# A change to a kernel

A Trainium2 kernel in raw Bass. Each change is traced through the code before it is run; then its result is given, and at the end why.

## The inputs

From the reference program:

~~~python
kernel_name = 'mk_conv_seq_d2_conv_nhwc768_r4_f8eabc'
~~~

The reference program's inputs, by name, type and shape:

~~~text
x: float32 [8, 16, 16, 192]
L0_conv_qkv_w: float32 [192, 576]
L0_conv_qkv_b: float32 [576]
L0_conv_proj_w: float32 [192, 192]
L0_conv_proj_b: float32 [192]
L0_conv_rel_pos_h: float32 [27, 16]
L0_conv_rel_pos_w: float32 [27, 16]
L0_conv_norm1_w: float32 [192]
L0_conv_norm1_b: float32 [192]
L0_conv_norm2_w: float32 [192]
L0_conv_norm2_b: float32 [192]
L0_conv_fc1_w: float32 [192, 768]
L0_conv_fc1_b: float32 [768]
L0_conv_fc2_w: float32 [768, 192]
L0_conv_fc2_b: float32 [192]
L1_conv_ln1_g: float32 [192]
L1_conv_ln1_b: float32 [192]
L1_conv_w_qkv: float32 [192, 576]
L1_conv_b_qkv: float32 [576]
L1_conv_w_proj: float32 [192, 192]
L1_conv_b_proj: float32 [192]
L1_conv_rel_pos_h: float32 [27, 16]
L1_conv_rel_pos_w: float32 [27, 16]
L1_conv_ln2_g: float32 [192]
L1_conv_ln2_b: float32 [192]
L1_conv_w_fc1: float32 [192, 768]
L1_conv_b_fc1: float32 [768]
L1_conv_w_fc2: float32 [768, 192]
L1_conv_b_fc2: float32 [192]
~~~

## The kernel

This version passes the check below. Parts that the changes do not touch are left out, as marked.

~~~python
from contextlib import ExitStack
import concourse.bass as bass
from concourse import mybir
F32 = mybir.dt.float32
F32R = mybir.dt.float32r
ALU = mybir.AluOpType
ACT = mybir.ActivationFunctionType
AX = mybir.AxisListType.X
P = 128
IMAGES, SIDE, D = 8, 16, 192
TOK = SIDE * SIDE
TILES = TOK // P
HEADS = 12
HD = D // HEADS
WS = 14
EDGE = SIDE - WS
MLP = 4 * D
MC = MLP // P
LO = D - P
QKV = 3 * D
WCOLS = 2 * D + 2 * P
GH = HEADS // 2
GF = GH * HD
GR = GH * WS
VW = HD + 1
NSEG = 3
NEG = -1.0e30
SETUP_DVE = 2 * 3
STACK_SETUP = 2 * (TILES + 1)
ZEROED = 2 + 2 + 2
COLS = 4 + 4 + MC + 2
V_LOADS = 16 * 2 * 3
W_LOADS = 16 * 2 * 5
STACK_ON_DVE = [h in (9, 10) for h in range(HEADS)]
EPS = (1e-5, 1e-6)
R_QLO, R_RHI, R_RLO, R_MASK, R_MAX = 2 * HD, 3 * HD, 3 * HD + 2 * WS, 3 * HD + 4 * WS, 3 * HD + 4 * WS + 4
KROWS = 3 * HD
LAYER_IN = ["qkv_w", "qkv_b", "proj_w", "proj_b", "fc1_w", "fc2_w", "fc2_b"]
CONSTS = ["ident", "key_rows", "query_mask", "pad_mask", "head_mask"]
def build(nc, x, layers, const, out):
    x_t = x.rearrange("b h w d -> (b h w) d").rearrange("(t p) d -> p t d", p=P)
    out_t = out.rearrange("b h w d -> (b h w) d").rearrange("(t p) d -> p t d", p=P)
    with ExitStack() as ctx:
        def sb(name, shape, dt=F32):
            return ctx.enter_context(nc.sbuf_tensor(name, shape, dt))
        def sem(name):
            return ctx.enter_context(nc.semaphore(name))
        X = sb("X", [P, IMAGES * TILES, D])
        ident = sb("ident", [P, P])
        key_rows = sb("key_rows", [P, TOK])
        query_mask = sb("query_mask", [P, TILES, 4])
        pad_mask = sb("pad_mask", [P, NSEG, TILES * HEADS])
        head_mask = sb("head_mask", [GF, GH])
        minus_half = sb("minus_half", [P, TILES])
        wqkv_in = sb("wqkv_in", [P, 2, WCOLS])
        w1_in = sb("w1_in", [P, 2, MLP])
        wqkv_hi, wqkv_lo = sb("wqkv_hi", [P, 2, WCOLS], F32R), sb("wqkv_lo", [P, 2, WCOLS], F32R)
        w1_hi, w1_lo = sb("w1_hi", [P, 2, MLP], F32R), sb("w1_lo", [P, 2, MLP], F32R)
        wp, w2, qkvb, pb, b2, columns, n1, n2, b1, rel, rel_heads, kb, kb_blocks = ([] for _ in range(13))
        for L in range(2):
            wp.append(sb(f"wp{L}", [P, 2, D]))
            w2.append(sb(f"w2{L}", [P, MC, D]))
            qkvb.append(sb(f"qkvb{L}", [P, QKV]))
            pb.append(sb(f"pb{L}", [P, D]))
            b2.append(sb(f"b2{L}", [P, D]))
            columns.append(sb(f"columns{L}", [P, COLS]))
            n1.append(columns[L][:, 0:4].rearrange("p (c w) -> p c w", c=2))
            n2.append(columns[L][:, 4:8].rearrange("p (c w) -> p c w", c=2))
            b1.append(columns[L][:, 8:8 + MC])
            rel.append(sb(f"rel{L}", [GF, 2, 2 * WS - 1]))
            rel_heads.append(sb(f"rel_heads{L}", [GF, 2, 2 * WS - 1, GH]))
            kb.append(columns[L][0:GF, 8 + MC:COLS])
            kb_blocks.append(sb(f"kb_blocks{L}", [GF, 2, GH]))
        norm_s = [sb(f"norm_s{i}", [P, TILES, 6]) for i in range(2)]
        norm_mv = [sb(f"norm_mv{i}", [P, TILES, 2]) for i in range(2)]
        norm_var = [sb(f"norm_var{i}", [P, TILES]) for i in range(2)]
# ... lines 77 to 84 left out
        RW = 2 * HEADS * WS + HEADS
# ... lines 86 to 91 left out
        v_ones = [sb(f"v_ones{i}", [P, TILES, HEADS, VW]) for i in range(2)]
# ... lines 93 to 99 left out
        row_max = sb("row_max", [P, HEADS, TILES])
        top = sb("top", [P, TILES, HEADS])
        neg_top = sb("neg_top", [P, TILES, 2, HEADS], F32R)
        neg_top_t = sb("neg_top_t", [2 * HEADS, TOK], F32R)
        pad_sum = sb("pad_sum", [P, TILES, HEADS])
        pad_out = sb("pad_out", [P, TILES, HEADS, HD])
        NP = 2
        probs = [sb(f"probs{i}", [P, 2, TOK]) for i in range(NP)]
        den = sb("den", [P, TILES, HEADS])
        att = sb("att", [P, TILES, D])
        att_t = sb("att_t", [P, 2, TOK])
        hid = sb("hid", [P, MC, TOK])
        def bank(name):
            return ctx.enter_context(nc.psum_tensor(name, [P, 512], F32))
        FB = bank("front")
        TB, QB = bank("stack_transposes"), bank("by_query")
        KB = [bank(f"by_key{i}") for i in range(2)]
        VB = bank("times_v")
        BB = [bank(f"back{i}") for i in range(2)]
        def fc1_psum(m):
            return BB[(1, 0, 1)[m // 2]][:, (m % 2) * TOK:(m % 2 + 1) * TOK]
        s_x0, s_x, s_const = sem("x0_loaded"), sem("x_loaded"), sem("const_loaded")
        s_vec, s_w, s_wx, s_wy = sem("vectors_loaded"), sem("weights_loaded"), sem("wqkv_loaded"), sem("w1_loaded")
        s_zero = sem("buffers_zeroed")
        s_setup, s_stack0 = sem("vectors_ready"), sem("stack_constants_ready")
        s_kb = sem("k_bias_scaled")
        s_wxs, s_wxh, s_wxl = sem("wqkv_scaled"), sem("wqkv_hi_done"), sem("wqkv_lo_done")
# ... lines 127 to 142 left out
        s_v = sem("v_copied")
        s_pmax, s_psub, s_pexp = sem("pad_segment_max"), sem("pad_shifted"), sem("pad_exp")
        s_psum, s_pcomb, s_pmask, s_pqb, s_ptop = (sem(n) for n in (
            "pad_segment_sum", "pad_combined", "pad_masked", "pad_with_q_bias", "pad_top"))
        s_tr = sem("stacks_transposed")
        s_sta, s_std = sem("stacks_ready_by_act"), sem("stacks_ready_by_dve")
        s_s, s_smax = sem("scores_by_query"), sem("row_max")
        s_top, s_nhi, s_nlo = sem("top"), sem("neg_top_hi"), sem("neg_top_lo")
        s_nt, s_nto, s_nd = sem("neg_top_transposed"), sem("neg_top_t_ready"), sem("neg_top_stacked")
        s_padhalf = sem("pad_sum_of_two")
        s_wsub, s_wexp, s_wmul, s_padsum, s_padout = (sem(n) for n in (
            "pad_weight_arg", "pad_weight_exp", "pad_weight", "pad_sum", "pad_out"))
        s_st, s_ex, s_av = sem("scores_by_key"), sem("probs"), sem("prob_times_v")
        s_n1, s_n2, s_att = sem("att_sums"), sem("att_reciprocal"), sem("att_normalised")
        s_at, s_ato, s_pr = sem("att_transposed"), sem("att_t_ready"), sem("projection")
        s_xb, s_xa, s_xb2 = sem("x_plus_proj_bias"), sem("x_after_attention"), sem("x_plus_fc2_bias")
        s_f1, s_ge, s_f2, s_xm = sem("fc1"), sem("gelu"), sem("fc2"), sem("x_after_mlp")
        s_out = sem("out_stored")
        def settle(eng, n):
            if not isinstance(n, int):
                eng.nop(nofuse=True)
        def x_slot(n0, n):
            return X[:, bass.ds((n - n0) * TILES, TILES), :] if not isinstance(n, int) \
                else X[:, (n - n0) * TILES:(n - n0 + 1) * TILES, :]
        def run(eng, *steps):
            def iteration(i, items):
                for slot in range(HEADS):
                    for step in steps:
                        for d in items:
                            n, L, par = i(d)
                            step(n, L, par, slot - HEADS * d)
            def static(i):
                items = [d for d in (-2, -1, 0, 1) if 0 <= i + d < 2 * IMAGES]
                iteration(lambda d: (i + d, (i + d) // IMAGES, (i + d) % 2), items)
            for i in range(-1, 3):
                static(i)
            for L in range(2):
                first = IMAGES * L + 3
                with eng.Fori(0, (IMAGES - 4) // 2, 1) as j:
                    for odd in range(2):
                        iteration(lambda d: (j * 2 + (first + odd + d), L, (first + odd + d) % 2), (-2, -1, 0, 1))
                for i in range(first + IMAGES - 4, first + IMAGES if L == 0 else 2 * IMAGES + 2):
                    static(i)
        def peeled(n):
            return isinstance(n, int)
        def from_second(n):
            return not peeled(n) or n >= 2
        block = ctx.enter_context(nc.Block())
        @block.sync
        def _(sp):
            def load_wqkv(L):
                w = layers[L]["qkv_w"]
                sp.dma_start(wqkv_in[:, 0, 0:QKV], w[0:P, :]).then_inc(s_wx, 16)
                sp.dma_start(wqkv_in[0:LO, 1, 0:QKV], w[P:D, :]).then_inc(s_wx, 16)
                sp.dma_start(wqkv_in[LO:P, 1, 0:QKV], w[P:D, :]).then_inc(s_wx, 16)
            def load_w1(L):
                w = layers[L]["fc1_w"]
                sp.dma_start(w1_in[:, 0, :], w[0:P, :]).then_inc(s_wy, 16)
                sp.dma_start(w1_in[0:LO, 1, :], w[P:D, :]).then_inc(s_wy, 16)
                sp.dma_start(w1_in[LO:P, 1, :], w[P:D, :]).then_inc(s_wy, 16)
            sp.dma_start(x_slot(0, 0), x_t[:, 0:TILES, :]).then_inc(s_x0, 16)
            load_wqkv(0)
            for name, tile in zip(CONSTS, (ident, key_rows, query_mask, pad_mask, head_mask)):
                sp.dma_start(tile[:], const[name]).then_inc(s_const, 16)
            for L in range(2):
                p = layers[L]
                sp.dma_start(qkvb[L][:, :], p["qkv_b"].unsqueeze(0).broadcast_to([P, QKV])).then_inc(s_vec, 16)
                sp.dma_start(rel[L][:, :, :], p["rel"]).then_inc(s_vec, 16)
                sp.dma_start(columns[L][:, :], p["columns"]).then_inc(s_vec, 16)
            sp.dma_start(X[:, TILES:, :], x_t[:, TILES:, :]).then_inc(s_x, 16)
            load_w1(0)
            for L in range(2):
                p = layers[L]
                for tile, name in ((pb[L], "proj_b"), (b2[L], "fc2_b")):
                    sp.dma_start(tile[:, :], p[name].unsqueeze(0).broadcast_to([P, D])).then_inc(s_w, 16)
                sp.dma_start(wp[L][:, 0, :], p["proj_w"][0:P, :]).then_inc(s_w, 16)
                sp.dma_start(wp[L][0:LO, 1, :], p["proj_w"][P:D, :]).then_inc(s_w, 16)
                sp.dma_start(w2[L][:, :, :], p["fc2_w"].rearrange("(m f) n -> f m n", f=P)).then_inc(s_w, 16)
            sp.wait_ge(s_wxl, 1)
            sp.wait_ge(s_wxh, 1)
            load_wqkv(1)
            def stack_neg_top(n, L, par, t):
                if t == 13:
                    sp.wait_ge(s_nto, n + 1)
                    settle(sp, n)
                    sp.wait_ge(s_s, HEADS * (n + 1))
                    settle(sp, n)
                    for part in range(2):
                        sp.dma_start(q_stack[par][R_MAX + part:R_MAX + part + 1, :, :].bitcast(F32),
                                     neg_top_t[part * HEADS:(part + 1) * HEADS, :].bitcast(F32)).then_inc(s_nd, 16)
            def store(n, L, par, t):
                if t == 35 and peeled(n) and n == 0:
                    sp.wait_ge(s_wyl, 1)
                    sp.wait_ge(s_wyh, 1)
                    load_w1(1)
                if t == 35 and L == 1:
                    sp.wait_ge(s_xm, n + 1)
                    settle(sp, n)
                    dst = out_t[:, bass.ds((n - IMAGES) * TILES, TILES), :] if not peeled(n) \
                        else out_t[:, (n - IMAGES) * TILES:(n - IMAGES + 1) * TILES, :]
                    sp.dma_start(dst, x_slot(IMAGES, n)).then_inc(s_out, 16)
            run(sp, stack_neg_top, store)
            sp.wait_ge(s_out, 16 * IMAGES)
        @block.gpsimd
        def _(pool):
            pool.memset(wqkv_in[:, :, QKV:WCOLS], 0.0).then_inc(s_zero, 1)
            pool.memset(minus_half[:, :], -0.5).then_inc(s_zero, 1)
            for par in range(2):
                pool.memset(v_ones[par][:, :, :, HD:VW], 1.0).then_inc(s_zero, 1)
            pool.wait_ge(s_zero, ZEROED)
            pool.wait_ge(s_const, 16 * len(CONSTS))
            def constant_rows(par):
                for a in range(TILES):
                    pool.tensor_copy(q_stack_tok[par][:, a, :, R_MASK:R_MASK + 4],
                                     query_mask[:, a, :].unsqueeze(1).broadcast_to([P, HEADS, 4])).then_inc(s_stack0, 1)
                pool.tensor_copy(k_stack[par][:, :, :],
                                 key_rows[:, :].unsqueeze(1).broadcast_to([P, HEADS, TOK])).then_inc(s_stack0, 1)
            def rstd(i, n):
                pool.wait_ge(n_var[i], n + 1)
                pool.wait_ge(n_hat[i], n)
                settle(pool, n)
                pool.tensor_tensor(norm_rstd[i][:, :], norm_var[i][:, :], minus_half[:, :],
                                   ALU.pow).then_inc(n_rstd[i], 1)
            def add_bias(L, n, bias, done):
                xs = x_slot(IMAGES * L, n)
                pool.tensor_tensor(xs, xs, bias[:, :].unsqueeze(1).broadcast_to([P, TILES, D]),
                                   ALU.add).then_inc(done, 1)
            def split_weights(L):
                pool.wait_ge(s_wx, 48 * (L + 1))
                pool.tensor_scalar(wqkv_in[:, :, D:2 * D], wqkv_in[:, :, D:2 * D], HD ** -0.5, None,
                                   ALU.mult).then_inc(s_wxs, 1)
                pool.wait_ge(s_wxs, L + 1)
                pool.wait_ge(s_qkv, 3 * IMAGES * L)
                pool.tensor_copy(wqkv_hi[:, :, :], wqkv_in[:, :, :]).then_inc(s_wxh, 1)
                pool.wait_ge(s_wxh, L + 1)
                pool.tensor_tensor(wqkv_lo[:, :, :], wqkv_in[:, :, :], wqkv_hi[:, :, :].bitcast(F32),
                                   ALU.subtract).then_inc(s_wxl, 1)
            def split_w1(L):
                pool.wait_ge(s_wy, 48 * (L + 1))
                pool.wait_ge(s_f1, MC * IMAGES * L)
                pool.tensor_copy(w1_hi[:, :, :], w1_in[:, :, :]).then_inc(s_wyh, 1)
                pool.wait_ge(s_wyh, L + 1)
                pool.tensor_tensor(w1_lo[:, :, :], w1_in[:, :, :], w1_hi[:, :, :].bitcast(F32),
                                   ALU.subtract).then_inc(s_wyl, 1)
            def biases_and_pads(n, L, par, t):
# ... lines 288 to 307 left out
                            last = pool.tensor_tensor(dst[:, :, lo:hi], src[:, :, lo:hi],
                                                      m.broadcast_to([P, 2 * HEADS, hi - lo]), ALU.subtract)
                    last.then_inc(s_psub, 1)
                if t == 2:
                    pool.wait_ge(s_qkvo, 3 * (n + 1))
                    if from_second(n):
                        pool.wait_ge(s_av, HEADS * (n - 1))
                    settle(pool, n)
                    pool.tensor_copy(v_ones[par][:, :, :, 0:HD],
                                     v_new[:, :, :].rearrange("p a (h c) -> p a h c", c=HD)).then_inc(s_v, 1)
                if t == 9:
                    pool.wait_ge(s_psum, n + 1)
                    pool.wait_ge(s_wsub, n)
# ... lines 321 to 374 left out
            def roots(n, L, par, t):
                if t == -12:
                    rstd(0, n)
                if t == 29:
                    rstd(1, n)
            run(pool, biases_and_pads, roots)
        @block.scalar
        def _(act):
            act.wait_ge(s_wxs, 1)
            act.wait_ge(s_zero, ZEROED)
            act.activation(wqkv_hi[:, :, :], wqkv_in[:, :, :], ACT.Copy).then_inc(s_wxh, 1)
            def affine(i, n, L, bank):
                act.wait_ge(n_tr[i], n + 1)
                act.wait_ge(n_hi[i], n)
                act.wait_ge(n_lo[i], n)
                act.wait_ge(s_vec, V_LOADS)
                norm = (n1, n2)[i][L]
                for c in range(2):
                    last = act.activation(xn[i][:, c, :], bank[:, c * TOK:(c + 1) * TOK], ACT.Identity,
                                          bias=norm[:, c, 1:2], scale=norm[:, c, 0:1])
                last.then_inc(n_aff[i], 1)
            def exps(n, L, par, t):
                h = t - 14
                if 0 <= h < HEADS:
                    act.wait_ge(s_st, HEADS * n + h + 1)
                    if not (peeled(n) and n == 0) or h >= NP:
                        act.wait_ge(s_av, HEADS * n + h - NP + 1)
                    act.activation(probs[h % NP][:, :, :], KB[h % 2][:, :].rearrange("p (k t) -> p k t", k=2),
                                   ACT.Exp).then_inc(s_ex, 1)
            def rel_out(w, n):
                act.wait_ge(s_rel, 2 * n + w + 1)
                act.wait_ge(s_rt, TILES * n)
                act.activation(rel_t[:, w, :, :].rearrange("p g (r c) -> p g r c", c=SIDE),
                               FB[0:GR, :].rearrange("p (g r c) -> p g r c" if w == 0 else "p (g c r) -> p g r c",
                                                     g=2, r=SIDE), ACT.Copy).then_inc(s_relo, 1)
            def chain(n, L, par, t):
                if t == -10:
                    affine(0, n, L, FB)
                if t == -5:
# ... lines 414 to 416 left out
                    act.activation(q_t[:, :, :], FB[0:GF, :].rearrange("p (g t) -> p g t", g=2),
                                   ACT.Copy).then_inc(s_qto, 1)
                if t == -4:
                    rel_out(0, n)
# ... lines 421 to 444 left out
            def stacks(n, L, par, t):
                if 0 <= t < HEADS and not STACK_ON_DVE[t]:
                    h = t
                    act.wait_ge(s_tr, HEADS * n + h + 1)
                    act.wait_ge(s_stack0, STACK_SETUP)
                    if from_second(n):
                        act.wait_ge(s_st, HEADS * (n - 2) + h + 1)
                    act.activation(q_stack[par][:, h, :], TB[:, 0:TOK], ACT.Copy)
                    act.activation(k_stack[par][0:KROWS, h, :], TB[0:KROWS, TOK:2 * TOK],
                                   ACT.Copy).then_inc(s_sta, 1)
            def neg_top_out(n, L, par, t):
                if t == 13:
                    act.wait_ge(s_nt, n + 1)
                    act.wait_ge(s_nd, 32 * n)
                    act.activation(neg_top_t[:, :], BB[1][0:2 * HEADS, 0:TOK], ACT.Copy).then_inc(s_nto, 1)
            def chain_end(n, L, par, t):
                if t == -4:
                    rel_out(1, n)
                if t == 30:
                    affine(1, n, L, BB[0])
            def gelus(n, L, par, t):
                if t == 32:
                    for m in range(MC):
                        act.wait_ge(s_f1, MC * n + 2 * (m // 2) + 2)
                        act.wait_ge(s_f2, TILES * n)
                        act.activation(hid[:, m, :], fc1_psum(m), ACT.Gelu,
                                       bias=b1[L][:, m:m + 1]).then_inc(s_ge, 1)
            run(act, neg_top_out, exps, chain, stacks, chain_end, gelus)
        @block.vector
        def _(dve):
            for par in range(2):
                dve.memset(q_stack_tok[par][:, :, :, :].bitcast(F32), 0.0).then_inc(s_zero, 1)
            dve.wait_ge(s_wx, 48)
            dve.tensor_scalar(wqkv_in[:, :, D:2 * D], wqkv_in[:, :, D:2 * D], HD ** -0.5, None,
                              ALU.mult).then_inc(s_wxs, 1)
            def setup_vectors():
                dve.wait_ge(s_vec, V_LOADS)
                dve.wait_ge(s_const, 16 * len(CONSTS))
                for l in range(2):
                    dve.tensor_scalar(qkvb[l][:, D:2 * D], qkvb[l][:, D:2 * D], HD ** -0.5, None,
# ... lines 485 to 512 left out
            def norm_hat(i, n, L):
                xs = x_slot(IMAGES * L, n)
                dve.wait_ge(n_rstd[i], n + 1)
                dve.wait_ge(n_tr[i], n)
                for a in range(TILES):
                    mean, r = norm_mv[i][:, a, 0:1], norm_rstd[i][:, a:a + 1]
                    dve.tensor_scalar(xhat[i][:, a, 0:P], xs[:, a, 0:P], mean, r, ALU.subtract, ALU.mult)
                    last = dve.tensor_scalar(
                        xhat[i][:, a, P:2 * P].rearrange("p (t f) -> p t f", t=2),
                        xs[:, a, P:D].unsqueeze(1).broadcast_to([P, 2, LO]), mean, r, ALU.subtract, ALU.mult)
                last.then_inc(n_hat[i], 1)
            def split_norm(i, n):
                dve.wait_ge(n_aff[i], n + 1)
                dve.wait_ge(s_qkv if i == 0 else s_f1, (3 if i == 0 else MC) * n)
                dve.tensor_copy(xn_hi[i][:, :, :], xn[i][:, :, :]).then_inc(n_hi[i], 1)
                dve.wait_ge(n_hi[i], n + 1)
                dve.tensor_tensor(xn_lo[i][:, :], xn[i][:, 0, :], xn_hi[i][:, 0, :].bitcast(F32), ALU.subtract)
                dve.tensor_tensor(xn_hi[i][LO:P, 1, :], xn[i][LO:P, 1, :], xn_hi[i][LO:P, 1, :].bitcast(F32),
                                  ALU.subtract).then_inc(n_lo[i], 1)
            def split_rel(n, par, a):
                dve.wait_ge(s_rto, TILES * n + a + 1)
                rows = q_stack_tok[par][:, a, :, R_RHI:R_RLO].rearrange("p h (w k) -> p w h k", w=2)
                low = q_stack_tok[par][:, a, :, R_RLO:R_MASK].rearrange("p h (w k) -> p w h k", w=2)
                src = rel_tok[:, a, 0:2 * HEADS * WS].rearrange("p (w h k) -> p w h k", w=2, k=WS)
                dve.tensor_copy(rows, src).then_inc(s_rhi, 1)
                dve.wait_ge(s_rhi, TILES * n + a + 1)
                dve.tensor_tensor(low, src, rows.bitcast(F32), ALU.subtract).then_inc(s_rlo, 1)
            def chain(n, L, par, t):
# ... lines 541 to 601 left out
                    dve.wait_ge(s_top, n)
                    dve.tensor_reduce(pad_top[:, :], pad_max[:, :, :, :].rearrange("p s a h -> p (a h) s"), AX,
                                      ALU.max).then_inc(s_ptop, 1)
                if t == 31:
                    split_norm(1, n)
                if t == 27:
                    dve.wait_ge(s_av, HEADS * (n + 1))
                    dve.wait_ge(s_padout, n + 1)
                    dve.wait_ge(s_padsum, n + 1)
                    dve.wait_ge(s_at, n)
                    dve.wait_ge(s_att, n)
                    o = VB[:, :].rearrange("p (a t) -> p a t", a=TILES)[:, :, 0:HEADS * VW] \
                        .rearrange("p a (h c) -> p a h c", c=VW)
                    a4 = att[:, :, :].rearrange("p a (h c) -> p a h c", c=HD)
                    dve.tensor_tensor(a4, o[:, :, :, 0:HD], pad_out[:, :, :, :], ALU.add)
                    dve.tensor_tensor(den[:, :, :], o[:, :, :, HD], pad_sum[:, :, :], ALU.add).then_inc(s_n1, 1)
                    dve.wait_ge(s_n1, n + 1)
                    dve.reciprocal(den[:, :, :], den[:, :, :]).then_inc(s_n2, 1)
                    dve.wait_ge(s_n2, n + 1)
                    dve.tensor_tensor(a4, a4, den[:, :, :].unsqueeze(3).broadcast_to([P, TILES, HEADS, HD]),
                                      ALU.mult).then_inc(s_att, 1)
                if t == 29:
# ... lines 624 to 626 left out
                    dve.tensor_tensor(xs, xs, BB[1][:, 0:TILES * D].rearrange("p (a d) -> p a d", d=D),
                                      ALU.add).then_inc(s_xa, 1)
                    dve.wait_ge(s_xa, n + 1)
                    norm_stats(1, n, L)
            def row_maxima(n, L, par, t):
                if 0 <= t < HEADS and STACK_ON_DVE[t]:
                    dve.wait_ge(s_tr, HEADS * n + t + 1)
                    dve.wait_ge(s_stack0, STACK_SETUP)
                    if from_second(n):
                        dve.wait_ge(s_st, HEADS * (n - 2) + t + 1)
# ... lines 637 to 681 left out
            def finish(n, L, par, t):
                if t == 35:
                    xs = x_slot(IMAGES * L, n)
                    dve.wait_ge(s_f2, TILES * (n + 1))
                    dve.wait_ge(s_xb2, n + 1)
                    dve.tensor_tensor(xs, xs, BB[0][:, 0:TILES * D].rearrange("p (a d) -> p a d", d=D),
                                      ALU.add).then_inc(s_xm, 1)
            run(dve, chain, row_maxima, chain_end, finish)
        @block.tensor
        def _(pe):
            def split_product(psum, chunks):
                for i, (lhs, rhs) in enumerate(chunks):
                    last = pe.matmul(psum, lhs, rhs, start=(i == 0), stop=(i == len(chunks) - 1))
                return last
            def norm_transposes(i, n, bank):
                pe.wait_ge(n_hat[i], n + 1)
                for c in range(2):
                    for a in range(TILES):
                        last = pe.transpose(bank[:, c * TOK + a * P:c * TOK + (a + 1) * P],
                                            xhat[i][:, a, c * P:(c + 1) * P], ident[:, :])
                last.then_inc(n_tr[i], 1)
            def xn_times(psum, a, cols):
                tok = slice(a * P, (a + 1) * P)
                return split_product(psum, [
                    (xn_hi[0][:, 0, tok], wqkv_hi[:, 0, cols]), (xn_hi[0][:, 0, tok], wqkv_lo[:, 0, cols]),
                    (xn_lo[0][:, tok], wqkv_hi[:, 0, cols]),
                    (xn_hi[0][:, 1, tok], wqkv_hi[:, 1, cols]), (xn_hi[0][:, 1, tok], wqkv_lo[:, 1, cols])])
            def front(n, L, par, t):
# ... lines 710 to 748 left out
                if t in (-3, -2):
# ... lines 750 to 763 left out
                    last.then_inc(s_rt, 1)
            def scores_by_key(n, L, par, t):
                h = t - 14
                if 0 <= h < HEADS:
                    if h == 0:
                        pe.wait_ge(s_nd, 32 * (n + 1))
                    if not (peeled(n) and n == 0) or h >= 2:
                        pe.wait_ge(s_ex, HEADS * n + h - 1)
                    for c in range(2):
                        last = pe.matmul(KB[h % 2][:, c * TOK:(c + 1) * TOK], k_stack[par][:, h, c * P:(c + 1) * P],
                                         q_stack[par][:, h, :], start=True, stop=True)
                    last.then_inc(s_st, 1)
            def times_v(n, L, par, t):
                h = t - 15
                if 0 <= h < HEADS:
                    if h == 0:
                        pe.wait_ge(s_n1, n)
                        pe.wait_ge(s_v, n + 1)
                    pe.wait_ge(s_ex, HEADS * n + h + 1)
                    for a in range(TILES):
                        for c in range(2):
                            last = pe.matmul(VB[:, a * TOK + h * VW:a * TOK + (h + 1) * VW],
                                             probs[h % NP][:, c, a * P:(a + 1) * P], v_ones[par][:, c, h, :],
                                             start=(c == 0), stop=(c == 1))
                    last.then_inc(s_av, 1)
            def evacuated(n, h):
                by_dve = sum(STACK_ON_DVE[:h + 1])
                if STACK_ON_DVE[h]:
                    pe.wait_ge(s_std, sum(STACK_ON_DVE) * n + by_dve)
                else:
                    pe.wait_ge(s_sta, (HEADS - sum(STACK_ON_DVE)) * n + h + 1 - by_dve)
            def stacks(n, L, par, t):
                h = t - 1
                if 0 <= h < HEADS:
                    evacuated(n, h)
                    if not (peeled(n) and n == 0 and h == 0):
                        pe.wait_ge(s_smax, HEADS * n + h)
                    for a in range(TILES):
                        last = pe.matmul(QB[:, a * TOK:(a + 1) * TOK], q_stack[par][:, h, a * P:(a + 1) * P],
                                         k_stack[par][:, h, :], start=True, stop=True)
                    last.then_inc(s_s, 1)
# ... lines 805 to 839 left out
            def fc1(n, L, m):
                f = slice(m * P, (m + 1) * P)
                split_product(fc1_psum(m), [
                    (w1_hi[:, 0, f], xn_hi[1][:, 0, :]), (w1_lo[:, 0, f], xn_hi[1][:, 0, :]),
                    (w1_hi[:, 0, f], xn_lo[1][:, :]),
                    (w1_hi[:, 1, f], xn_hi[1][:, 1, :]), (w1_lo[:, 1, f], xn_hi[1][:, 1, :])]).then_inc(s_f1, 1)
            def back(n, L, par, t):
                if t == 27:
                    pe.wait_ge(s_att, n + 1)
                    pe.wait_ge(s_xm, n)
                    for a in range(TILES):
                        pe.transpose(BB[0][:, a * P:(a + 1) * P], att[:, a, 0:P], ident[:, :])
                        last = pe.transpose(BB[0][0:LO, TOK + a * P:TOK + (a + 1) * P], att[:, a, P:D], ident[:, :])
                    last.then_inc(s_at, 1)
                if t == 28:
                    pe.wait_ge(s_ato, n + 1)
                    pe.wait_ge(s_w, W_LOADS)
                    pe.wait_ge(s_nto, min(n + 2, 2 * IMAGES) if peeled(n) else n + 2)
                    for a in range(TILES):
                        last = split_product(BB[1][:, a * D:(a + 1) * D], [
                            (att_t[:, 0, a * P:(a + 1) * P], wp[L][:, 0, :]),
                            (att_t[0:LO, 1, a * P:(a + 1) * P], wp[L][0:LO, 1, :])])
                    last.then_inc(s_pr, 1)
                if t in (31, 32, 33):
                    if t == 31:
                        pe.wait_ge(n_lo[1], n + 1)
                        pe.wait_ge(s_wyl, L + 1)
                        pe.wait_ge(s_xa, n + 1)
                    elif t == 32:
                        pe.wait_ge(n_aff[1], n + 1)
                    else:
                        pe.wait_ge(s_ge, MC * n + 2)
                    for m in (2 * (t - 31), 2 * (t - 31) + 1):
                        fc1(n, L, m)
                if t in (34, 35):
                    a = t - 34
                    for m in range(MC):
                        if a == 0:
                            pe.wait_ge(s_ge, MC * n + max(m + 1, 4))
                        last = pe.matmul(BB[0][:, a * D:(a + 1) * D], hid[:, m, a * P:(a + 1) * P], w2[L][:, m, :],
                                         start=(m == 0), stop=(m == MC - 1))
                    last.then_inc(s_f2, 1)
            run(pe, first, scores_by_key, stacks, transposes, times_v, front, back)
def kernel(**inputs):
    import numpy as np
    import concourse.bacc as bacc
    from concourse.bass_utils import run_bass_kernel_spmd
    nc = bacc.Bacc("TRN2", target_bir_lowering=False, num_devices=1)
    arrays = {}
    def dram(name, a):
        a = np.ascontiguousarray(a)
        arrays[name] = a
        return nc.dram_tensor(name, a.shape, mybir.dt.from_np(a.dtype), kind="ExternalInput").ap()
    names = [dict(qkv_w="L0_conv_qkv_w", qkv_b="L0_conv_qkv_b", proj_w="L0_conv_proj_w", proj_b="L0_conv_proj_b",
                  rel_h="L0_conv_rel_pos_h", rel_w="L0_conv_rel_pos_w", n1_w="L0_conv_norm1_w",
                  n1_b="L0_conv_norm1_b", n2_w="L0_conv_norm2_w", n2_b="L0_conv_norm2_b", fc1_w="L0_conv_fc1_w",
                  fc1_b="L0_conv_fc1_b", fc2_w="L0_conv_fc2_w", fc2_b="L0_conv_fc2_b"),
             dict(qkv_w="L1_conv_w_qkv", qkv_b="L1_conv_b_qkv", proj_w="L1_conv_w_proj", proj_b="L1_conv_b_proj",
                  rel_h="L1_conv_rel_pos_h", rel_w="L1_conv_rel_pos_w", n1_w="L1_conv_ln1_g", n1_b="L1_conv_ln1_b",
                  n2_w="L1_conv_ln2_g", n2_b="L1_conv_ln2_b", fc1_w="L1_conv_w_fc1", fc1_b="L1_conv_b_fc1",
                  fc2_w="L1_conv_w_fc2", fc2_b="L1_conv_b_fc2")]
    x = dram("in_x", inputs["x"])
    layers = []
    for L, of in enumerate(names):
        layer = {k: dram(f"in_{k}_{L}", inputs[of[k]]) for k in LAYER_IN}
        columns = np.zeros((P, COLS), np.float32)
        for at, name in enumerate(("n1_w", "n1_b", "n2_w", "n2_b")):
            v, at = np.asarray(inputs[of[name]]), at + 2 * (at // 2)
            columns[:, at] = v[:P]
            columns[:, at + 2] = np.tile(v[P:], 2)
        columns[:, 8:8 + MC] = np.asarray(inputs[of["fc1_b"]]).reshape(MC, P).T
        columns[:GF, 8 + MC:] = np.asarray(inputs[of["qkv_b"]])[D:2 * D].reshape(2, GF).T
        layer["columns"] = dram(f"in_columns_{L}", columns)
        rels = [np.tile(np.asarray(inputs[of[r]])[::-1].T, (GH, 1)) for r in ("rel_h", "rel_w")]
        layer["rel"] = dram(f"in_rel_{L}", np.stack(rels, axis=1))
        layers.append(layer)
    r, c = np.divmod(np.arange(TOK), SIDE)
    window = 2 * (r >= WS) + (c >= WS)
    rows = np.zeros((P, TOK), np.float32)
    t = np.arange(TOK)
    for at in (R_RHI, R_RLO):
        rows[at + r % WS, t] = 1
        rows[at + WS + c % WS, t] = 1
    rows[R_MASK + window, t] = 1
    rows[R_MAX:R_MAX + 2] = 1
    w_tile = window.reshape(TILES, P).T
    q_mask = np.where(w_tile[:, :, None] == np.arange(4), 0, NEG).astype(np.float32)
    in_seg = np.stack([np.isin(w_tile, s) for s in ((1, 3), (1, 2, 3), (2, 3))], axis=1)
    p_mask = np.repeat(np.where(in_seg, 0, NEG)[:, :, :, None], HEADS, axis=3).reshape(P, NSEG, -1).astype(np.float32)
    h_mask = (np.arange(GF)[:, None] // HD == np.arange(GH)).astype(np.float32)
    const = {k: dram("c_" + k, a) for k, a in zip(CONSTS, (np.eye(P, dtype=np.float32), rows, q_mask, p_mask, h_mask))}
    out = nc.dram_tensor("out", (IMAGES, SIDE, SIDE, D), F32, kind="ExternalOutput").ap()
    build(nc, x, layers, const, out)
    r = run_bass_kernel_spmd(nc, [arrays], core_ids=[0])
    return r.results[0]["out"]
~~~

## The check

Each version is built for the chip and then run in the instruction-level simulator with its race detector on. The run must end, and the outputs must be finite and agree with the reference within bounds. A version can fail by a data race, a semaphore race, a deadlock, NaN or inf, wrong values, a read of memory that it has not written, or a refusal by the build. The simulator fills memory that was never written with NaN and refuses most reads of bytes that still belong to an earlier tile. The race detector takes semaphore waits and drains, with what follows from them, as order. Queue order serves between TensorE's matmuls and transposes, except in the row-tile case below; on another engine it does not order a compute instruction's write after an earlier compute instruction's read, whatever the distance. It also counts as data races, when nothing orders them, two engines on one PSUM bank and 32-partition quadrant, reads included; two matmuls from different row tiles of one tiling mode into one bank and quadrant; and two Pool instructions in which different Q7 cores both read or both write the same 16 partitions, the cores being counted from each operand's start partition. A wait on an engine's compute instruction covers its earlier compute instructions. Most reads of SBUF or PSUM bytes last written under another tensor's name are refused, padding included.

## Change 1, to the kernel above

~~~diff
--- before.py
+++ after.py
@@ -22,12 +22,14 @@
 GH = HEADS // 2
 GF = GH * HD
 GR = GH * WS
-VW = HD + 1
+VW = 32
+QUAD = P // VW
+QUADS = HEADS // QUAD
 NSEG = 3
 NEG = -1.0e30
 SETUP_DVE = 2 * 3
 STACK_SETUP = 2 * (TILES + 1)
-ZEROED = 2 + 2 + 2
+ZEROED = 2 + 4 + 2
 COLS = 4 + 4 + MC + 2
 V_LOADS = 16 * 2 * 3
 W_LOADS = 16 * 2 * 5
@@ -47,13 +49,12 @@
             return ctx.enter_context(nc.semaphore(name))
         X = sb("X", [P, IMAGES * TILES, D])
         ident = sb("ident", [P, P])
-        key_rows = sb("key_rows", [P, TOK])
         query_mask = sb("query_mask", [P, TILES, 4])
         pad_mask = sb("pad_mask", [P, NSEG, TILES * HEADS])
         head_mask = sb("head_mask", [GF, GH])
         minus_half = sb("minus_half", [P, TILES])
-        wqkv_in = sb("wqkv_in", [P, 2, WCOLS])
-        w1_in = sb("w1_in", [P, 2, MLP])
+        w1_in = sb("weights_in", [P, 2, MLP])
+        wqkv_in = w1_in[:, :, 0:WCOLS]
         wqkv_hi, wqkv_lo = sb("wqkv_hi", [P, 2, WCOLS], F32R), sb("wqkv_lo", [P, 2, WCOLS], F32R)
         w1_hi, w1_lo = sb("w1_hi", [P, 2, MLP], F32R), sb("w1_lo", [P, 2, MLP], F32R)
         wp, w2, qkvb, pb, b2, columns, n1, n2, b1, rel, rel_heads, kb, kb_blocks = ([] for _ in range(13))
@@ -103,12 +104,14 @@
         neg_top_t = sb("neg_top_t", [2 * HEADS, TOK], F32R)
         pad_sum = sb("pad_sum", [P, TILES, HEADS])
         pad_out = sb("pad_out", [P, TILES, HEADS, HD])
-        NP = 2
+        NP = 5
         probs = [sb(f"probs{i}", [P, 2, TOK]) for i in range(NP)]
         den = sb("den", [P, TILES, HEADS])
         att = sb("att", [P, TILES, D])
-        att_t = sb("att_t", [P, 2, TOK])
+        av_t = sb("av_t", [P, QUADS, TOK])
         hid = sb("hid", [P, MC, TOK])
+        att_t = hid[:, 0:2, :]
+        key_rows = hid[:, 0, :]
         def bank(name):
             return ctx.enter_context(nc.psum_tensor(name, [P, 512], F32))
         FB = bank("front")
@@ -116,6 +119,12 @@
         KB = [bank(f"by_key{i}") for i in range(2)]
         VB = bank("times_v")
         BB = [bank(f"back{i}") for i in range(2)]
+        def attention_psum(a, lo, hi):
+            if lo < 2 * QUAD:
+                b = BB[0][:, :].rearrange("p (a h c) -> p a h c", a=TILES, c=VW)
+                return b[:, a, lo:hi, :]
+            b = VB[:, TOK:2 * TOK].rearrange("p (a h c) -> p a h c", a=TILES, c=VW)
+            return b[:, a, lo - 2 * QUAD:hi - 2 * QUAD, :]
         def fc1_psum(m):
             return BB[(1, 0, 1)[m // 2]][:, (m % 2) * TOK:(m % 2 + 1) * TOK]
         s_x0, s_x, s_const = sem("x0_loaded"), sem("x_loaded"), sem("const_loaded")
@@ -149,6 +158,7 @@
         s_s, s_smax = sem("scores_by_query"), sem("row_max")
         s_top, s_nhi, s_nlo = sem("top"), sem("neg_top_hi"), sem("neg_top_lo")
         s_nt, s_nto, s_nd = sem("neg_top_transposed"), sem("neg_top_t_ready"), sem("neg_top_stacked")
+        s_avo, s_avt = sem("times_v_copied"), sem("times_v_transposed")
         s_padhalf = sem("pad_sum_of_two")
         s_wsub, s_wexp, s_wmul, s_padsum, s_padout = (sem(n) for n in (
             "pad_weight_arg", "pad_weight_exp", "pad_weight", "pad_sum", "pad_out"))
@@ -203,14 +213,13 @@
             sp.dma_start(x_slot(0, 0), x_t[:, 0:TILES, :]).then_inc(s_x0, 16)
             load_wqkv(0)
             for name, tile in zip(CONSTS, (ident, key_rows, query_mask, pad_mask, head_mask)):
-                sp.dma_start(tile[:], const[name]).then_inc(s_const, 16)
+                sp.dma_start(tile if name == "key_rows" else tile[:], const[name]).then_inc(s_const, 16)
             for L in range(2):
                 p = layers[L]
                 sp.dma_start(qkvb[L][:, :], p["qkv_b"].unsqueeze(0).broadcast_to([P, QKV])).then_inc(s_vec, 16)
                 sp.dma_start(rel[L][:, :, :], p["rel"]).then_inc(s_vec, 16)
                 sp.dma_start(columns[L][:, :], p["columns"]).then_inc(s_vec, 16)
             sp.dma_start(X[:, TILES:, :], x_t[:, TILES:, :]).then_inc(s_x, 16)
-            load_w1(0)
             for L in range(2):
                 p = layers[L]
                 for tile, name in ((pb[L], "proj_b"), (b2[L], "fc2_b")):
@@ -220,7 +229,7 @@
                 sp.dma_start(w2[L][:, :, :], p["fc2_w"].rearrange("(m f) n -> f m n", f=P)).then_inc(s_w, 16)
             sp.wait_ge(s_wxl, 1)
             sp.wait_ge(s_wxh, 1)
-            load_wqkv(1)
+            load_w1(0)
             def stack_neg_top(n, L, par, t):
                 if t == 13:
                     sp.wait_ge(s_nto, n + 1)
@@ -231,9 +240,13 @@
                         sp.dma_start(q_stack[par][R_MAX + part:R_MAX + part + 1, :, :].bitcast(F32),
                                      neg_top_t[part * HEADS:(part + 1) * HEADS, :].bitcast(F32)).then_inc(s_nd, 16)
             def store(n, L, par, t):
-                if t == 35 and peeled(n) and n == 0:
+                if t == 12 and peeled(n) and n == 0:
                     sp.wait_ge(s_wyl, 1)
                     sp.wait_ge(s_wyh, 1)
+                    load_wqkv(1)
+                if t == 0 and peeled(n) and n == IMAGES:
+                    sp.wait_ge(s_wxl, 2)
+                    sp.wait_ge(s_wxh, 2)
                     load_w1(1)
                 if t == 35 and L == 1:
                     sp.wait_ge(s_xm, n + 1)
@@ -248,7 +261,8 @@
             pool.memset(wqkv_in[:, :, QKV:WCOLS], 0.0).then_inc(s_zero, 1)
             pool.memset(minus_half[:, :], -0.5).then_inc(s_zero, 1)
             for par in range(2):
-                pool.memset(v_ones[par][:, :, :, HD:VW], 1.0).then_inc(s_zero, 1)
+                pool.memset(v_ones[par][:, :, :, HD:HD + 1], 1.0).then_inc(s_zero, 1)
+                pool.memset(v_ones[par][:, :, :, HD + 1:VW], 0.0).then_inc(s_zero, 1)
             pool.wait_ge(s_zero, ZEROED)
             pool.wait_ge(s_const, 16 * len(CONSTS))
             def constant_rows(par):
@@ -256,7 +270,7 @@
                     pool.tensor_copy(q_stack_tok[par][:, a, :, R_MASK:R_MASK + 4],
                                      query_mask[:, a, :].unsqueeze(1).broadcast_to([P, HEADS, 4])).then_inc(s_stack0, 1)
                 pool.tensor_copy(k_stack[par][:, :, :],
-                                 key_rows[:, :].unsqueeze(1).broadcast_to([P, HEADS, TOK])).then_inc(s_stack0, 1)
+                                 key_rows.unsqueeze(1).broadcast_to([P, HEADS, TOK])).then_inc(s_stack0, 1)
             def rstd(i, n):
                 pool.wait_ge(n_var[i], n + 1)
                 pool.wait_ge(n_hat[i], n)
@@ -271,7 +285,8 @@
                 pool.wait_ge(s_wx, 48 * (L + 1))
                 pool.tensor_scalar(wqkv_in[:, :, D:2 * D], wqkv_in[:, :, D:2 * D], HD ** -0.5, None,
                                    ALU.mult).then_inc(s_wxs, 1)
-                pool.wait_ge(s_wxs, L + 1)
+                pool.memset(wqkv_in[:, :, QKV:WCOLS], 0.0).then_inc(s_wxs, 1)
+                pool.wait_ge(s_wxs, L + 2)
                 pool.wait_ge(s_qkv, 3 * IMAGES * L)
                 pool.tensor_copy(wqkv_hi[:, :, :], wqkv_in[:, :, :]).then_inc(s_wxh, 1)
                 pool.wait_ge(s_wxh, L + 1)
@@ -311,7 +326,7 @@
                 if t == 2:
                     pool.wait_ge(s_qkvo, 3 * (n + 1))
                     if from_second(n):
-                        pool.wait_ge(s_av, HEADS * (n - 1))
+                        pool.wait_ge(s_av, QUADS * (n - 1))
                     settle(pool, n)
                     pool.tensor_copy(v_ones[par][:, :, :, 0:HD],
                                      v_new[:, :, :].rearrange("p a (h c) -> p a h c", c=HD)).then_inc(s_v, 1)
@@ -398,7 +413,7 @@
                 if 0 <= h < HEADS:
                     act.wait_ge(s_st, HEADS * n + h + 1)
                     if not (peeled(n) and n == 0) or h >= NP:
-                        act.wait_ge(s_av, HEADS * n + h - NP + 1)
+                        act.wait_ge(s_av, QUADS * n + (h - NP) // QUAD + 1)
                     act.activation(probs[h % NP][:, :, :], KB[h % 2][:, :].rearrange("p (k t) -> p k t", k=2),
                                    ACT.Exp).then_inc(s_ex, 1)
             def rel_out(w, n):
@@ -462,6 +477,11 @@
                     rel_out(1, n)
                 if t == 30:
                     affine(1, n, L, BB[0])
+                if t in (18, 22, 26):
+                    g = (t - 18) // QUAD
+                    act.wait_ge(s_av, QUADS * n + g + 1)
+                    act.wait_ge(s_avt, n)
+                    act.activation(av_t[:, g, :], VB[:, 0:TOK], ACT.Copy).then_inc(s_avo, 1)
             def gelus(n, L, par, t):
                 if t == 32:
                     for m in range(MC):
@@ -605,16 +625,17 @@
                 if t == 31:
                     split_norm(1, n)
                 if t == 27:
-                    dve.wait_ge(s_av, HEADS * (n + 1))
+                    dve.wait_ge(s_avt, n + 1)
                     dve.wait_ge(s_padout, n + 1)
                     dve.wait_ge(s_padsum, n + 1)
                     dve.wait_ge(s_at, n)
                     dve.wait_ge(s_att, n)
-                    o = VB[:, :].rearrange("p (a t) -> p a t", a=TILES)[:, :, 0:HEADS * VW] \
-                        .rearrange("p a (h c) -> p a h c", c=VW)
                     a4 = att[:, :, :].rearrange("p a (h c) -> p a h c", c=HD)
-                    dve.tensor_tensor(a4, o[:, :, :, 0:HD], pad_out[:, :, :, :], ALU.add)
-                    dve.tensor_tensor(den[:, :, :], o[:, :, :, HD], pad_sum[:, :, :], ALU.add).then_inc(s_n1, 1)
+                    for lo, hi in ((0, 2 * QUAD), (2 * QUAD, HEADS)):
+                        o = attention_psum(slice(None), lo, hi)
+                        dve.tensor_tensor(a4[:, :, lo:hi, :], o[:, :, :, 0:HD], pad_out[:, :, lo:hi, :], ALU.add)
+                        last = dve.tensor_tensor(den[:, :, lo:hi], o[:, :, :, HD], pad_sum[:, :, lo:hi], ALU.add)
+                    last.then_inc(s_n1, 1)
                     dve.wait_ge(s_n1, n + 1)
                     dve.reciprocal(den[:, :, :], den[:, :, :]).then_inc(s_n2, 1)
                     dve.wait_ge(s_n2, n + 1)
@@ -774,17 +795,19 @@
                                          q_stack[par][:, h, :], start=True, stop=True)
                     last.then_inc(s_st, 1)
             def times_v(n, L, par, t):
-                h = t - 15
-                if 0 <= h < HEADS:
-                    if h == 0:
+                if t in (18, 22, 26):
+                    g = (t - 18) // QUAD
+                    pe.wait_ge(s_ex, HEADS * n + (g + 1) * QUAD)
+                    if g == 0:
+                        pe.wait_ge(s_v, n + 1)
                         pe.wait_ge(s_n1, n)
-                        pe.wait_ge(s_v, n + 1)
-                    pe.wait_ge(s_ex, HEADS * n + h + 1)
-                    for a in range(TILES):
-                        for c in range(2):
-                            last = pe.matmul(VB[:, a * TOK + h * VW:a * TOK + (h + 1) * VW],
-                                             probs[h % NP][:, c, a * P:(a + 1) * P], v_ones[par][:, c, h, :],
-                                             start=(c == 0), stop=(c == 1))
+                    if not (peeled(n) and n == 0 and g == 0):
+                        pe.wait_ge(s_avo, QUADS * n + g)
+                    for c in range(2):
+                        for i in range(QUAD):
+                            h = g * QUAD + i
+                            last = pe.matmul(VB[i * VW:(i + 1) * VW, 0:TOK], v_ones[par][:, c, h, :],
+                                             probs[h % NP][:, c, :], start=(c == 0), stop=(c == 1))
                     last.then_inc(s_av, 1)
             def evacuated(n, h):
                 by_dve = sum(STACK_ON_DVE[:h + 1])
@@ -844,6 +867,14 @@
                     (w1_hi[:, 0, f], xn_lo[1][:, :]),
                     (w1_hi[:, 1, f], xn_hi[1][:, 1, :]), (w1_lo[:, 1, f], xn_hi[1][:, 1, :])]).then_inc(s_f1, 1)
             def back(n, L, par, t):
+                if t == 26:
+                    pe.wait_ge(s_avo, QUADS * (n + 1))
+                    pe.wait_ge(s_xm, n)
+                    for g in range(QUADS):
+                        for a in range(TILES):
+                            last = pe.transpose(attention_psum(a, g * QUAD, (g + 1) * QUAD),
+                                                av_t[:, g, a * P:(a + 1) * P], ident[:, :])
+                    last.then_inc(s_avt, 1)
                 if t == 27:
                     pe.wait_ge(s_att, n + 1)
                     pe.wait_ge(s_xm, n)
@@ -879,7 +910,7 @@
                         last = pe.matmul(BB[0][:, a * D:(a + 1) * D], hid[:, m, a * P:(a + 1) * P], w2[L][:, m, :],
                                          start=(m == 0), stop=(m == MC - 1))
                     last.then_inc(s_f2, 1)
-            run(pe, first, scores_by_key, stacks, transposes, times_v, front, back)
+            run(pe, first, scores_by_key, times_v, stacks, transposes, front, back)
 def kernel(**inputs):
     import numpy as np
     import concourse.bacc as bacc
~~~

### Trace

1. The diff, in order.
 - Constants: `VW` 17→32, `QUAD`=4, `QUADS`=3, `ZEROED` 6→8.
 - SBUF: `key_rows` and `wqkv_in` lose their own tensors. `wqkv_in` becomes columns 0:640 of `weights_in`.
 - `NP` 2→5. `av_t` is new. `att_t` and `key_rows` become views of `hid`.
 - `attention_psum` maps heads 0-7 to BB[0] and heads 8-11 to VB columns 256:512.
 - Semaphores `s_avo` and `s_avt` are new.
 - SP: `load_w1(0)`, `load_wqkv(1)` and `load_w1(1)` move.
 - Pool: two memsets per `v_ones`, a memset in `split_weights`, `s_wxs` wait `L + 2`, and an `s_av` wait in units of `QUADS`.
 - ACT: `exps` waits `QUADS * n + (h - NP) // QUAD + 1`. Copies VB→`av_t` are added at t=18, 22, 26.
 - DVE: t=27 reads two PSUM parts after `s_avt`.
 - PE: `times_v` runs per group of four at t=18, 22, 26. Transposes back are added at t=26. `times_v` moves ahead of `stacks`.

2. Setup counts. `s_zero` receives two from Pool, four from the `v_ones` memsets and two from DVE, which is 8 = `ZEROED`. `s_wxs` for L=0 is 1 from DVE. `split_weights(1)` adds the scaling (2) and the memset (3) and waits for 3, so both are covered. The two touch disjoint columns, 192:384 and 576:640.

3. Does a load overwrite `weights_in` while it is still read? `load_w1(0)` follows `s_wxl` 1 and `s_wxh` 1, the two readers of the qkv weights. `load_wqkv(1)` follows `s_wyl` 1 and `s_wyh` 1. `load_w1(1)` follows `s_wxl` 2 and `s_wxh` 2. The zero columns lost to `w1` are rewritten by the new memset. Where `split_w1` and `split_weights(1)` are called lies in `biases_and_pads`, partly left out, so their placement stays undecided here.

4. Does `key_rows` in `hid` survive? It is loaded before Pool's `s_const` wait and read into `k_stack`. The first `att_t` write for n=0 needs `s_at` from PE t=27. That sits behind stack copies which wait `s_stack0` for `STACK_SETUP`, so the reads precede it. The exact wait on the `att_t` writer is in left-out lines.

5. `att_t` against fc2 of the previous item: PE t=27 has `pe.wait_ge(s_xm, n)`, and `s_xm` n follows `s_f2` 2n. The transposes that feed `att_t` therefore come after the old `hid` reads. Gelu of n then overwrites `hid` after `s_f1` MC·n+2, whose matmuls stand behind the projection on PE. The wait covers the earlier PE read of `att_t`.

6. `times_v` operands: `v_ones[:, c, h, :]` is [128,32] and `probs` is [128,256], so the output is 32 partitions by 256 fp32, within a bank. Outputs begin at 0/32/64/96. Interleaving four open groups is safe because, in the Trainium skill's PSUM page, `first_mm` clears bank × written quadrants only, and each i has its own quadrant. All share one row tile (K=128), so no row-tile clash arises.

7. VB between engines. Group g waits `s_avo` 3n+g, so the ACT copy of the prior group is done. Group 0 waits `s_n1` n, so the DVE read of columns 256:512 is done. The t=26 transposes wait `s_avo` 3(n+1) and `s_xm` n. ACT copies wait `s_av`, and DVE waits `s_avt` n+1. BB[0] is reused at PE t=27 only after `s_att` n+1. These close.

8. `probs` reuse inside one item, NP=5. h=5 reuses head 0's slot and waits 3n+0+1, group 0. h=8 reuses head 3: 3//4+1=1, group 0. h=9 reuses head 4: 4//4+1=2, group 1. h=11 reuses head 6: 6//4+1=2. All are right.

9. `probs` reuse across items. The slot is `h % NP`, restarted at each item, and 12 is not a multiple of 5. Last users in item n−1: slot 0 head 10, slot 1 head 11, slot 2 head 7, slot 3 head 8, slot 4 head 9. Waits for item n:
 - h=1: (−4)//4+1=0 → 3n, enough.
 - h=2, 3, 4: likewise 3n.
 - h=0: (−5)//4=−2, +1=−1 → 3n−1.

 Head 10 belongs to group 2 of item n−1, whose increment brings `s_av` to 3n. The count is one short.

10. Does anything else order h=0? For n=1, ACT at slot 2 has n=1 at t=14 and n=0 at t=26. ACT's step order is neg_top_out, exps, chain, stacks, chain_end, gelus. The `s_av` ≥ 3 wait of item 0's copy (t=26, chain_end) comes after `exps` in that slot. Earlier ACT copies waited only up to `s_av` 2. The other wait in `exps` is `s_st` ≥ 13.

11. PE in the same slot runs `scores_by_key` (n=1, h=0), which raises `s_st` to 13, then `times_v` (n=0, g=2), which reads `probs[3], [4], [0], [1]`. The increment that releases ACT thus stands before the reads, not after them. `s_nd` and `s_ex` waits on PE concern earlier work. So the ACT write of `probs[0]` starts on `s_st` 13 and `s_av` 2, while PE reads head 10 from `probs[0]` in eight matmuls released by `s_ex` 12.

12. Could PE's read be ordered before the ACT write by some hidden line? The whole of `exps` and `times_v` is printed. Left-out lines in ACT's `chain` come later in the slot, and those of earlier slots cannot wait on a group 2 that PE issues only after the scores. `neg_top_out` at t=13 is an earlier slot too. The race recurs for every n from 1 to 15, static or looped: n=8 waits 23 where 24 is needed.

13. Deadlock: `s_st` for h=0 precedes `times_v` on PE, and the ACT copy at t=26 follows with `s_av` available. PE's t=26 transposes then get `s_avo`. DVE t=27 follows one slot later. No cycle shows in the printed waits. The space change is about +3.9 KB per partition (probs +6144, av_t +3072, v_ones +2880, less 8192 for removed tensors); the total cannot be formed.

14. Weighing: the memory and weight sharing closes on printed waits, apart from what rests on left-out lines, such as the call sites and the wait on the `att_t` writer. The `probs[0]` write at h=0 against group 2 of the previous item has no ordering line on any schedule, and is met first at n=1. Overwritten probabilities could also give wrong values, but the detector should report the unordered pair first. The forecast is a data race in SBUF.

Verdict before the run: it fails with a data race (chance of passing: 4 in 100).

### Result

The version failed with a data race.

~~~text
RaceCondition: Single-core race (core 0)
WRITE(probs0) without proper synchronization with prior op READ(probs0) which is PE instruction #411, but this WRITE is only synchronized with PE instructions through #408.
Prior Instruction I-6095 :  PE Matmult out=[dt.float32@times_v_set+32768:[[512, 32], [1, 256]]] in=[dt.float32@probs0_set:[[512, 128], [1, 256]], dt.float32@v_ones0_set+320:[[768, 128], [1, 32]]] start_tensor_calc=True stop_tensor_calc=False tile_size=(128, 32) tile_position=(0, 64) 
Current Instruction I-1240 : ACT Activation wait:S[prob_times_v]>=2 out=[dt.float32@probs0_set:[[512, 128], [1, 512]]] in=[dt.float32@by_key0_set:[[512, 128], [1, 512]], 0, 1, 0] func=ActivationFunctionType.Exp  update:S[probs]++1
~~~

## Trying a fix

Steps 9 to 11 found this fault: the ACT `Exp` waits `prob_times_v` for only 2 while PE #411 reads head 10 from `probs0`; order reaches only #408. A repair must raise the count to 3n at h=0; no other printed `s_av` wait is short.

~~~diff
--- before.py
+++ after.py
@@ -414,5 +414,5 @@
                     act.wait_ge(s_st, HEADS * n + h + 1)
                     if not (peeled(n) and n == 0) or h >= NP:
-                        act.wait_ge(s_av, QUADS * n + (h - NP) // QUAD + 1)
+                        act.wait_ge(s_av, QUADS * n + max((h - NP) // QUAD + 1, 0))
                     act.activation(probs[h % NP][:, :, :], KB[h % 2][:, :].rearrange("p (k t) -> p k t", k=2),
                                    ACT.Exp).then_inc(s_ex, 1)
~~~

At h=0 the wait becomes 3n, reached only after group 2 of the previous item; the other heads keep their counts. PE issues that group in the same slot right after the scores, needing `s_ex` 12n and an earlier ACT copy, so no cycle arises. The remaining risk is a fault hidden by this one: the call sites of the weight splits and the `att_t` writer are left out, and the SBUF total is already accepted by the build. A pass is likely. Chance of passing: 86 in 100.

The patched version passed the check.

The pass confirms that the higher count at h=0 orders the pair and that no deadlock follows; it says nothing of a chip, where the patched version was not run. It cures the fault, and gives up the overlap of that `Exp` with group 2. "A repair must raise the count" is too strong: `NP = 6` would make the old count right, at 2048 more bytes per partition, if they fit.

## Why change 1 failed

The deciding rule is arithmetic in the code: a slot `h % NP` restarts at each item, so `h - NP` names its previous user across items only if `NP` divides `HEADS`. Before the change `NP = 2` divided 12 and `s_av` counted single heads, which protected these lines.

A chip is exposed too: the Trainium skill's overview calls unsynchronised access by parallel engines a real hazard, so ACT may overwrite head 10's probabilities (not run).

The trace in hindsight. The forecast was right, by the real cause. Step 9 decided it, and steps 10 and 11 showed that nothing else orders the pair.

Step 11 is false in "PE reads head 10 from `probs[0]` in eight matmuls": the group has eight matmuls, and two of them, one per c, read `probs[0]`.

Steps 3 and 4 rested partly on left-out lines, the call sites of the weight splits and the wait before `att_t` is written. The patched version keeps that sharing and passes the check, which settles those doubts for the simulator only.

To carry over. When a ring's depth or the unit of its release count changes, work out for the first slots of the next item which user last held each slot, and compare its count with the wait.
